# A change to a kernel

A Trainium2 kernel in raw Bass. Each change is traced through the code before it is run; then its result is given, and at the end why.

## The inputs

The reference program's inputs, by name, type and shape:

~~~text
L0_attn_a_x: float32 [8, 512, 128]
L0_attn_a_Wq: float32 [128, 128]
L0_attn_a_bq: float32 [128]
L0_attn_a_Wk: float32 [128, 128]
L0_attn_a_bk: float32 [128]
L0_attn_a_Wv: float32 [128, 128]
L0_attn_a_bv: float32 [128]
L0_attn_a_Wr: float32 [128, 512]
L0_attn_a_br: float32 [512]
L0_attn_a_Wo: float32 [128, 128]
L0_attn_a_bo: float32 [128]
L0_attn_b_W_qkv: float32 [768, 128]
L0_attn_b_W_proj: float32 [128, 256]
L0_attn_b_lambda_q1: float32 [8]
L0_attn_b_lambda_q2: float32 [8]
L0_attn_b_lambda_k1: float32 [8]
L0_attn_b_lambda_k2: float32 [8]
L0_ffn_Wg: float32 [128, 8]
L0_ffn_bg: float32 [8]
L0_ffn_W1: float32 [8, 128, 512]
L0_ffn_b1: float32 [8, 512]
L0_ffn_W2: float32 [8, 512, 128]
L0_ffn_b2: float32 [8, 128]
~~~

## The kernel

This version passes the check below. Parts that the changes do not touch are left out, as marked.

~~~python
from contextlib import ExitStack
import numpy as np
import concourse.bass as bass
from concourse import mybir
F32 = mybir.dt.float32
F16 = mybir.dt.float16
BF16 = mybir.dt.bfloat16
I32 = mybir.dt.int32
U32 = mybir.dt.uint32
ALU = mybir.AluOpType
ACT = mybir.ActivationFunctionType
AX = mybir.AxisListType.X
B = 8
S = 512
D = 128
T = B * S
NE = 8
FH = 512
FT = 4 * 7 + NE - 1
REG = 7 * S + 128
ROWW = 259
EPS = 1e-5
WEW = FH + 4 * D + D
BIAS = {"bv": (0, 128), "bo": (128, 128), "bg": (256, 8)}
BIASW = 3
NA, NBT = 6, 4
HLN = 6
DIRECT = 4
DIRECTS = 16 * 12
NB = 2 * B
NG = 4 * B + 8 * B
SCALE_A = float(1.0 / np.sqrt(40.0))
SCALE_B = float(8 ** -0.5)
SEGS = [(0, 3), (3, 8), (8, 14), (14, 16)]
NS = len(SEGS)
BLOCKS = [(k, t) for k, (lo, hi) in enumerate(SEGS) for t in range(4 * (hi - lo) + NE - 1)]
TAIL = [m for m, (k, t) in enumerate(BLOCKS) if k == NS - 1]
NM = len(BLOCKS)
M0 = TAIL[0]
OB = 0
RB = [1, 2, 3, 4, 5, 6, 7]
MOST = {"lead": 6, "score": 3, "smax": 4, "other": 3}
def first_of(b):
    return 4 * b if b < B else 4 * B + 8 * (b - B)
def batch_of(g):
    return g // 4 if g < 4 * B else B + (g - 4 * B) // 8
def end_of(b):
    return first_of(b + 1) - 1
def seg_of(b):
    return [k for k, (lo, hi) in enumerate(SEGS) if lo <= b < hi][0]
def closes(b):
    return b + 1 == SEGS[seg_of(b)][1]
def n_blocks(k):
    n = 4 * (SEGS[k][1] - SEGS[k][0]) + NE - 1
    return n - NE if k == NS - 1 else n
def tiles_of(b):
    n0 = NA * b if b < B else NA * B + NBT * (b - B)
    return range(n0, n0 + (NA if b < B else NBT))
def half_of_pair(g):
    return g < 4 * B and g % 2 == 0
def out_count(g):
    return (g + 1) // 2 if g < 4 * B else 2 * B + g - 4 * B + 1
def needs(g):
    gl, n0 = g - first_of(batch_of(g)), tiles_of(batch_of(g))[0]
    return (n0, n0 + 1, n0 + 2 + gl) if batch_of(g) < B else (n0 + gl // 4, n0 + 2 + gl // 4)
def v_count(b):
    return b + 1 if b < B else B + 2 * (b - B) + 2
def second_half(g):
    return g >= 4 * B and (g - 4 * B) % 8 >= 4
def added(g):
    return 0 if g < 4 * B else 4 * ((g - 4 * B) // 8) + max(0, (g - 4 * B) % 8 - 3)
def copied(sl):
    return DIRECTS if sl else 0
def first_column(n):
    return (n - 1 if n < 3 else n) if n < NA else n % NA
def put_count(n):
    return 48 * (n // HLN)
def quick0(b):
    return b < 2 or b == B
def quick1(b):
    return closes(b)
def tp_count(g):
    return copied(g % 4) + (32 * (g // 4) if g < 4 * B else 32 * (B - 1) + 16 * ((g - 4 * B) // 4 + 1))
AT_COUNT = [b + 1 if b < B else B + 2 * (b - B) + 2 for b in range(NB)]
GD = 17
RTN = 20
def weight_slot(m):
    if m < M0:
        return m % 7
    return f"t{m - M0}" if m < M0 + 5 else (m - 5) % 7
def weight_count(m):
    return 16 * sum(1 for o in range(m + 1) if weight_slot(o) == weight_slot(m))
def weight_before(m):
    old = [o for o in range(m) if weight_slot(o) == weight_slot(m)]
    return old[-1] if old else None
def x_sem(m):
    return (f"ldx{m % 6}", 16 * (m // 6 + 1)) if m < M0 else (f"ldxt{BLOCKS[m][1] % NE}", 16 * (BLOCKS[m][1] // NE + 1))
# ... lines 98 to 104 stand in the diff
    t, n = BLOCKS[m][1], n_blocks(NS - 1)
    return (f"sot{t}", 16) if t < n else ("sot", 16 * NE)
def ends_of_segment(k):
    ms = [m for m in range(NM) if BLOCKS[m][0] == k]
    return ms if k == NS - 1 else ms[-6:]
STAGES = {
    "smax": ("tensor", 0.216), "score": ("tensor", 0.216), "pv": ("tensor", 0.88), "mrow": ("tensor", 0.11), "oturn": ("tensor", 0.44),
    "hturn": ("tensor", 0.44), "feat": ("tensor", 0.86), "vproj": ("tensor", 1.1), "aturn": ("tensor", 0.44), "oproj": ("tensor", 1.1), "gturn": ("tensor", 0.44), "glogit": ("tensor", 0.92),
    "gplace": ("tensor", 0.21), "xturn": ("tensor", 0.11), "up": ("tensor", 0.89), "down": ("tensor", 0.89),
    "lead": ("tensor", 0.86), "lead_hi": ("scalar", 0.69), "lead_lo": ("vector", 0.75), "warm": ("tensor", 0.43),
    "rowmax": ("vector", 1.13), "normal": ("vector", 0.74), "join": ("gpsimd", 0.73), "split": ("gpsimd", 1.85), "ln_stats": ("vector", 1.3),
    "ln_apply": ("gpsimd", 3.14), "ln_apply_q": ("vector", 1.45), "columns": ("vector", 3.0),
    "resid": ("vector", 0.605),
    "gate_max": ("vector", 0.5), "gate_pick": ("vector", 0.3), "gate_slot": ("vector", 0.42), "route": ("vector", 0.47),
    "xcopy": ("scalar", 0.26), "plus_b2": ("vector", 0.35), "silu_b": ("vector", 0.605), "combine": ("vector", 0.27),
    "lambda_sums": ("vector", 0.5), "lambdas": ("vector", 0.3), "bias_parts": ("vector", 0.5),
    "expo": ("scalar", 0.49), "mcopy": ("scalar", 0.18), "ocopy": ("scalar", 0.49), "hcopy": ("scalar", 0.49), "raw": ("scalar", 0.5), "fhi": ("scalar", 0.585),
    "vcopy": ("scalar", 0.58), "b_hi": ("scalar", 1.05), "acopy": ("scalar", 0.49), "gcopy": ("scalar", 0.49),
    "gate_exp": ("scalar", 0.25), "silu_z": ("scalar", 0.48), "weigh": ("scalar", 0.265), "plus_p": ("gpsimd", 0.46), "mix": ("vector", 1.4), "wsum": ("tensor", 0.86), "silu_t": ("scalar", 0.49), "lambda_exp": ("scalar", 0.25),
    "index": ("gpsimd", 0.2), "ln_rstd": ("gpsimd", 1.36), "turned": ("gpsimd", 7.4), "silu_p": ("gpsimd", 2.64), "b_lo": ("gpsimd", 2.27), "scatter": ("gpsimd", 4.9), "send": ("gpsimd", 1.2),
    "xload": ("sync", 0.6), "setup": ("sync", 0.6), "put": ("sync", 1.8), "direct": ("sync", 3.6), "stack": ("sync", 1.2), "mput": ("sync", 0.6), "weights": ("sync", 1.1),
    "rows": ("sync", 1.1), "blank": ("sync", 0.6), "fill": ("sync", 9.0), "weights_b": ("sync", 0.6), "weights_p": ("sync", 0.6),
    "wload": ("sync", 1.0), "wstore": ("sync", 0.6),
}
TURN = 0.097
HOP = {"tensor": 0.21, "vector": 0.13, "scalar": 0.14, "gpsimd": 0.15, "sync": 0.05}
LANDS = {"direct": 2.5, "xload": 4.0, "setup": 3.0, "put": 5.5, "stack": 3.2, "mput": 2.0, "weights": 5.0, "rows": 4.2, "blank": 6.0, "weights_b": 4.0,
         "weights_p": 3.0, "wload": 14.0, "wstore": 8.0, "scatter": 4.0, "fill": 5.0, "send": 4.0}
FROM = [(19.77, 0.35), (33.0, 0.5), (82.0, 0.5), (100.00, 0.10)]
WEIGHT = {"tensor": 0.08, "vector": 0.0, "scalar": 0.0, "gpsimd": 0.0, "sync": 0.0}
def lands(stage, index, hop):
    if stage == "stack" and index[0] < 4 * B:
        return 7.0
    if stage == "put" and index[0] >= NA * B:
        return 2.6
    return LANDS.get(stage, hop)
MAIN = ("smax", "rowmax", "score", "expo", "pv")
ENGINES = ("tensor", "vector", "scalar", "gpsimd", "sync")
def schedule(ticks=False):
    clock = {"tensor": 0.0, "vector": 3.5, "scalar": 3.0, "gpsimd": 5.0, "sync": 1.8}
    order = {e: [] for e in ENGINES}
    ended, ring, marks = {}, {}, []
    rows_free, shape = [0.0] * 4, ["whole"]
    idle = {bank: 0.0 for bank in RB}
    holder = {bank: None for bank in RB}
    asked, blocked = {e: [] for e in ENGINES}, {}
    def after(*events):
        yield ("after", events)
    def do(rank, stage, *index, us=None, engine=None):
        yield from behind(stage, index)
        yield ("do", rank, stage, index, 0, us, engine)
    def fill_bank(rank, stage, *index, us=None):
        yield from behind(stage, index)
        yield ("do", rank, stage, index, 1, us, None)
    def fill_pair(rank, stage, *index):
        yield ("do", rank, stage, index, 2 if index[-1] % 4 < 3 else 1, None, None)
    def free_banks(n):
        best = None
        for bank in idle:
            if all(bank + i in idle for i in range(n)):
                parts = sum(1 for o in (bank - 1, bank + n) if o in idle)
                key = (max(idle[bank + i] for i in range(n)), parts, bank)
                if best is None or key < best:
                    best = key
        return best and (best[0], best[2], n)
    def find_banks(n, t, stage):
        kind = stage if stage in MOST else "other"
        held = sum(1 for bank in RB if bank not in idle and (holder[bank][0] if holder[bank][0] in MOST else "other") == kind)
        most = len(RB) if ("scored", (NG - 1,)) in ended else MOST[kind]
        if held >= most:
            return None
        pair, single = free_banks(2) if n == 2 and held + 2 <= most else None, free_banks(1)
        if single is None:
            return None
        if n == 2 and held > 1 and kind == "smax":
            return pair
        return pair if pair and pair[0] <= max(t, single[0]) else single
    def shape_of(stage, index):
        if stage in ("smax", "score") and index[0] >= 4 * B:
            return "rows"
# ... lines 185 to 189 left out
    def behind(stage, index):
        if stage in ("silu_b", "plus_b2", "silu_p", "silu_z", "combine", "weigh", "plus_p"):
            before = [m for m in range(index[0]) if on_pool(m) == on_pool(index[0])]
# ... lines 193 to 310 left out
    def setups():
        yield from do(-9, "bias_parts")
        ranks = (-9, -5, -4.9, -4.5, -4, -4, -1, 8, 8, 12)
        for i, n in enumerate((1, 4, 1, 1, 1, 1, 5, NS, 4, 2)):
# ... lines 315 to 432 left out
    def batch_ends():
        for b in range(NB):
# ... lines 435 to 468 left out
            if seg_of(b) == NS - 1:
# ... lines 470 to 479 left out
    def scattered(b, rank):
        yield from do(rank, "scatter", b)
        if closes(b) and seg_of(b) < NS - 1:
            yield from after(("route", (seg_of(b), 0)))
            yield from do(rank, "fill", seg_of(b))
    def rank_of(m):
        k, i = BLOCKS[m]
        return FROM[k][0] + FROM[k][1] * i
    def fetch_weights(ms):
        for m in ms:
            k, i = BLOCKS[m]
            rank = rank_of(m) - 1
            if k == NS - 1 and i < 5:
                rank = 60
                yield from after(("scored", (4 * B - 1,)))
            if k < NS - 1 or i >= NE:
                yield from after(("route", (k, 6)))
            yield from after(("wstore", (NE - 1,)))
            if weight_before(m) is not None:
                yield from after(("down", (weight_before(m),)))
            if k < NS - 1 and i > 2:
                yield ("behind", ("rows", (m - 3,)))
            yield from do(rank, "weights", m)
    def fetch_rows(ms):
        for m in ms:
            k, i = BLOCKS[m]
# ... lines 506 to 508 left out
            if k == NS - 1:
# ... lines 510 to 516 left out
            if k < NS - 1 or i >= NE:
                yield from after(("route", (k, 7)))
            yield from do(rank, "rows", m, us=0.46 if k == NS - 1 and i < NE else 1.1)
# ... lines 520 to 526 left out
    def expert(m):
        rank, tail = rank_of(m), BLOCKS[m][0] == NS - 1
        first, back_z = (M0, 6) if tail else (0, 2)
        if late(m):
# ... lines 531 to 545 left out
        if on_pool(m):
# ... lines 547 to 554 left out
        if on_pool(m):
# ... lines 556 to 663 left out
def build(nc, a):
    with ExitStack() as ctx:
# ... lines 666 to 720 left out
        WE = sb("WE", [128, 7, WEW], F32)
# ... lines 722 to 724 left out
        xs = [nc.dram_tensor(f"xs{i}", [NE * REG + 128, ROWW], F32, kind="Internal").ap() for i in range(NS)]
# ... lines 726 to 740 left out
            def wait_ge(self, name, value):
                if self.past.get(name, 0) < value:
                    self.eng.wait_ge(sem(name), value)
                    self.past[name] = value
# ... lines 745 to 751 left out
        def nth(m):
            return sum(1 for o in range(m + 1) if on_pool(o) == on_pool(m))
        def ready(what, m):
            return f"{what}{'p' if on_pool(m) else 'v'}", nth(m)
# ... lines 756 to 773 left out
        def freed(stage, *index):
            i = index[0]
            return {
# ... lines 777 to 787 left out
                "xturn": lambda: ("xt", i + 1),
                "wsum": lambda: ("mix", 2 * i + 1),
                "smax": lambda: ("mx", reduced[index]),
                "score": lambda: ("exp", scored[index]),
                "up": lambda: ("fz", nth(i)) if on_pool(i) else ("fsv", nth(i)),
                "down": lambda: ("fw", nth(i)) if on_pool(i) else ("fxv", nth(i)),
            }[stage]()
        def bank_of(stage, *index):
            return ring[stage, index][0][0], [freed(before[0], *before[1]) for _, before in ring[stage, index] if before]
        block = ctx.enter_context(nc.Block())
        @block.sync
        def _(eng):
            on = On(eng)
            def direct(g, w):
                on.wait_ge("split", 2 + g)
                if g > 1:
                    on.wait_ge("mr0", 16)
                for o in range(3):
                    i = 1 if o == 2 - w else 0
                    eng.dma_start(SA[96 + 8 * o:104 + 8 * o, g, w], HL[32 * g:32 * g + 32, 1 + w, i, :]).then_inc(sem(f"tp{g}"), 16)
                    eng.dma_start(SA[32 * o:32 * o + 32, g, w], HL[:, 2 + g, i, :]).then_inc(sem(f"tp{g}"), 16)
            def xload(b):
                on.wait_ge(f"scat{b % 4}", 64 * (b // 4))
                if b >= B:
                    for m in ends_of_segment(seg_of(b - B)):
                        on.wait_ge(*sent_sem(m))
                src = x_v if b < B else x2_v
                eng.dma_start(ROW[:, 4 * (b % 4):4 * (b % 4) + 4, 128:256], src[:, 4 * (b % B):4 * (b % B) + 4, :]).then_inc(
                    sem(f"ld_x{b % 4}"), 16)
            def put(n):
                i, done = n % HLN, sem(f"pw{n % HLN}")
                hi, lo = HL[:, i, 0, :], HL[:, i, 1, :]
                if n < NA * B:
                    b, x = n // NA, n % NA
                    on.wait_ge("split", n)
                    if b >= 3:
                        for sl in range(4):
                            on.wait_ge(f"tp{sl}", copied(sl) + 32 * (b - 2))
                    to = qka[b % 2]
                    if x < 2:
                        for o in range(3):
                            at = (384, 864)[x] + 32 * o
                            eng.dma_start(to[:, at:at + 32, :], lo if o == 2 - x else hi).then_inc(done, 16)
                    else:
                        high = HL[:, i, 0:1, :].broadcast_to([128, 2, 512])
                        eng.dma_start(to[x - 2, 0:256, :].rearrange("(o r) n -> r o n", o=2), high).then_inc(done, 16)
                        eng.dma_start(to[x - 2, 480:864, :].rearrange("(o r) n -> r o n", o=3)[:, 0:3:2, :], high).then_inc(done, 16)
                        low = HL[:, i, 1:2, :].broadcast_to([128, 2, 512])
                        eng.dma_start(to[x - 2, 256:960, :].rearrange("(o r) n -> r o n", o=2)[0:128], low).then_inc(done, 16)
                    return
                b, x = B + (n - NA * B) // NBT, (n - NA * B) % NBT
                on.wait_ge("bhi", (n - NA * B) // 2 + 1)
                on.wait_ge("blo", (n - NA * B) // 2 + 1)
                if b >= B + 2:
                    for sl in range(4):
                        on.wait_ge(f"tp{sl}", copied(sl) + 32 * (B - 1) + 32 * (b - 1 - B))
                w, s = x // 2, x % 2
                to = qkb[b % 2][4 * s:4 * s + 4, :, w, :].rearrange("g (j k) n -> (g j) k n", k=32)
                for o in range(3):
                    eng.dma_start(to[:, 8 * o:8 * o + 8, :], lo if o == 2 - w else hi).then_inc(done, 16)
            def stack(g):
                b, sl, gl = batch_of(g), g % 4, g - first_of(batch_of(g))
                on.wait_ge("st", scored_all[g - 4])
                for n in needs(g):
                    on.wait_ge(f"pw{n % HLN}", put_count(n))
                if b < B:
                    for w in range(2):
                        eng.dma_start(SA[0:120, sl, w].rearrange("p j n -> p (j n)"),
                                      qka[b % 2][gl, 480 * w:480 * w + 480, :].rearrange("(p j) n -> p (j n)", j=4)).then_inc(
                            sem(f"tp{sl}"), 16)
                else:
                    on.wait_ge("row24", 32)
                    eng.dma_start(SG[:, sl], qkb[b % 2][gl]).then_inc(sem(f"tp{sl}"), 16)
            def weights(m):
                k, t = BLOCKS[m]
                done = sem(f"ldw{weight_slot(m)}")
                w_ = block_place(m)[0]
                if k == NS - 1 and t < 5:
                    on.wait_ge("st", scored_all[4 * B - 1])
                on.wait_ge("wst0", 16)
                on.wait_ge("wst", 16 * (NE - 1))
                if weight_before(m) is not None:
                    on.wait_ge("fo", weight_before(m) + 1)
                if k == NS - 1 and t < NE:
                    eng.dma_start(w_, wx[128 * t:128 * t + 128, :]).then_inc(done, 16)
                    return
                on.wait_ge("rt", RTN * k + 18)
                at = FT + (t - NE if k == NS - 1 else t)
                v = eng.value_load(ri[0:1, k % 2, at:at + 1], min_val=0, max_val=(NE - 1) * 128)
                eng.dma_start(w_, wx[bass.ds(v, 128), :]).then_inc(done, 16)
            def wload(e):
                if e >= 2:
                    on.wait_ge("mix", 2 * (e - 2) + 2)
                if e >= 7:
                    on.wait_ge("wst0", 16)
                eng.dma_start(WE[:, e % 7, :], a["we"][128 * e:128 * e + 128, :]).then_inc(sem(f"wl{e % 2}"), 16)
                eng.dma_start(TH[:, e % 2, :], a["b1"][e].rearrange("(a n) -> a n", a=1).broadcast_to([128, FH])).then_inc(
                    sem(f"wl{e % 2}"), 16)
            def wstore(e):
                on.wait_ge("mix", 2 * e + 2)
                eng.dma_start(wx[128 * e:128 * e + 128, :], WE[:, e % 7, :]).then_inc(sem("wst" if e else "wst0"), 16)
            def rows(m):
                k, t = BLOCKS[m]
                x_ = block_place(m)[1]
                done, _ = x_sem(m)
                for b in range(max(SEGS[k][0], SEGS[k][1] - 4), SEGS[k][1]):
                    on.wait_ge(f"scat{b % 4}", 64 * (b // 4 + 1))
                if k == NS - 1:
                    on.wait_ge("st", scored_all[NG - 1])
                    on.wait_ge("blank", 16 * NE)
                    if t < NE:
                        eng.dma_start(x_, xs[k][REG * t:REG * t + 128, :]).then_inc(sem(done), 16)
                        return
                    on.wait_ge(*sent_sem(m - NE))
                else:
                    on.wait_ge("fill", 16 * NE * (k + 1))
                    if m >= 6:
                        on.wait_ge(*sent_sem(m - 6))
                on.wait_ge("pad", 16 * NS)
                on.wait_ge("rt", RTN * k + 20)
                at = t - NE if k == NS - 1 else t
                v = eng.value_load(ri[0:1, k % 2, at:at + 1], min_val=0, max_val=NE * REG)
                eng.dma_start(x_, xs[k][bass.ds(v, 128), :]).then_inc(sem(done), 16)
            def fill(k):
                on.wait_ge("rt", RTN * k + 2)
                for i in range(NE):
                    v = eng.value_load(ri[0:1, k % 2, 2 * FT + i:2 * FT + i + 1], min_val=i * REG, max_val=i * REG + 7 * S)
                    eng.dma_start(xs[k][bass.ds(v, 128), :], pad[:, :]).then_inc(sem("fill"), 16)
            def blank(i):
                k = NS - 1
                n = 4 * (SEGS[k][1] - SEGS[k][0])
                eng.dma_start(xs[k][i * REG:i * REG + 128 * n, :].rearrange("(t p) c -> p t c", p=128),
                              pad[:, :].rearrange("p (o c) -> p o c", o=1).broadcast_to([128, n, ROWW])).then_inc(sem("blank"), 16)
            def weights_b():
                on.wait_ge("pr", NA * B - 1)
                eng.dma_start(WA[:, 0:768], a["Wqkv"]).then_inc(sem("ld_wb"), 16)
            def weights_p():
                on.wait_ge("vp", B)
                on.wait_ge("op", B)
                eng.dma_start(WA[:, 768:1024].rearrange("p (c n) -> p c n", c=2), a["Wproj"]).then_inc(sem("ld_wp"), 16)
            def setup(i):
                if i in (0, 4, 5):
                    b = {0: 1, 4: 2, 5: 3}[i]
                    eng.dma_start(ROW[:, 4 * b:4 * b + 4, 128:256], x_v[:, 4 * b:4 * b + 4, :]).then_inc(sem(f"ld_x{b}"), 16)
                elif i == 1:
                    on.wait_ge("one", 2)
                    for sl in range(4):
                        eng.dma_start(SA[120:121, sl, 1].rearrange("p j n -> p (j n)"), one[0:4, 1, :]).then_inc(sem("row120"), 16)
                elif i == 2:
                    on.wait_ge("bs", 5)
                    eng.dma_start(bsd.rearrange("r (p c) -> p r c", p=128), bsp[:, :, :]).then_inc(sem("bsd"), 16)
                elif i == 3:
                    on.wait_ge("bsd", 16)
                    on.wait_ge("bz", 3)
                    eng.dma_start(BS[0:3, :], bsd).then_inc(sem("bsd"), 16)
                elif i == 6:
                    eng.dma_start(WG[:, :], a["Wg"]).then_inc(sem("ld_c"), 16)
                    eng.dma_start(CS[:, :, :], a["cs"]).then_inc(sem("ld_c"), 16)
                    eng.dma_start(c8[:, :], a["c8"]).then_inc(sem("ld_c"), 16)
                    eng.dma_start(e4[:, :], a["e4"]).then_inc(sem("ld_c"), 16)
                    eng.dma_start(tio[:, :], a["tio"]).then_inc(sem("ld_c"), 16)
                elif i == 7:
                    on.wait_ge("bz", 3)
                    for j in range(NS):
                        eng.dma_start(xs[j][NE * REG:NE * REG + 128, :], pad[:, :]).then_inc(sem("pad"), 16)
                elif i == 8:
# ... lines 954 to 961 left out
            eng.dma_start(FB[:, :], a["fb"]).then_inc(sem("ld_wa"), 16)
# ... lines 963 to 1281 left out
        def _(eng):
# ... lines 1283 to 1410 left out
            def route(k, i):
                b, tl, n, at = SEGS[k][1] - 1, k == NS - 1, n_blocks(k), RTN * k
# ... lines 1413 to 1469 left out
            def plus_b2(m):
# ... lines 1471 to 1473 left out
                eng.scalar_tensor_tensor(out=x_[:, 128:256], in0=w_[:, FH + 4 * D:WEW], scalar=x_[:, 256:257], in1=x_[:, 128:256],
                                         op0=ALU.mult, op1=ALU.add).then_inc(sem("fbp" if on_pool(m) else "fb"), 1)
# ... lines 1476 to 1480 left out
            def combine(m):
                x_ = block_place(m)[1]
                on.wait_ge("fo", m + 1)
                on.wait_ge("fb", nth(m))
# ... lines 1485 to 1515 left out
        def _(eng):
# ... lines 1517 to 1554 left out
            def b_lo(p):
                on.wait_ge("bhi", p + 1)
                for h in range(2):
                    hl = HL[:, (NA * B + 2 * p + h) % HLN, :, :]
                    lo = eng.tensor_tensor(hl[:, 1, :], RT[:, h, 0, :], hl[:, 0, :], ALU.subtract)
# ... lines 1560 to 1565 left out
            def scatter(b):
# ... lines 1567 to 1569 left out
                if k == NS - 1:
# ... lines 1571 to 1574 left out
            def silu_p(m):
                _, _, _, z, th = block_place(m)
                on.wait_ge("fth", m + 1)
                on.wait_ge("fz", nth(m))
                eng.tensor_tensor(th, th, z, ALU.mult).then_inc(sem("fq"), 1)
                on.wait_ge("fq", nth(m))
                eng.tensor_tensor(z, z, th, ALU.add).then_inc(sem("fsp"), 1)
            def plus_p(m):
                x_ = block_place(m)[1]
                on.wait_ge("fw", nth(m))
                on.wait_ge("fbp", nth(m))
                eng.tensor_tensor(x_[:, 128:256], x_[:, 128:256], x_[:, 0:128], ALU.add).then_inc(sem("fxp"), 1)
            def send(m):
                _, x_, _, _, _ = block_place(m)
                done, _ = sent_sem(m)
                dst = x2 if BLOCKS[m][0] < 2 else a["out"]
# ... lines 1591 to 1614 left out
            for k in range(2, NS):
# ... lines 1616 to 1626 left out
def kernel(**inputs):
# ... lines 1628 to 1641 left out
    fb = np.concatenate([by_row(i[pa + "bq"], 8), by_row(i[pa + "bk"], 8), by_row(i[pa + "br"], 32)]).reshape(NA, 128).T
# ... lines 1643 to 1654 left out
    fb = np.concatenate([fb, lb], axis=1)
    arrays = {
        "lw": lw, "x": i[pa + "x"].reshape(T, D), "Wq": wq, "Wk": wk, "Wv": i[pa + "Wv"], "Wr": wr, "fb": fb,
# ... lines 1658 to 1669 left out
~~~

## The check

Each version is built for the chip and then run in the instruction-level simulator with its race detector on. The run must end, and the outputs must be finite and agree with the reference within bounds. A version can fail by a data race, a semaphore race, a deadlock, NaN or inf, wrong values, a read of memory that it has not written, or a refusal by the build. The simulator fills memory that was never written with NaN and refuses most reads of bytes that still belong to an earlier tile.

## Change 1, to the kernel above

~~~diff
--- before.py
+++ after.py
@@ -98,7 +98,7 @@
 def late(m):
     return M0 - 12 <= m < M0
 def on_pool(m):
-    return 0 < BLOCKS[m][0] < NS - 1 and not late(m)
+    return 0 < BLOCKS[m][0] < NS - 1 and not late(m) and m % 3 != 2
 def sent_sem(m):
     if m < M0:
         return f"so{m % 6}", 16 * (m // 6 + 1)
~~~

### Trace

1. One hunk. `on_pool(m)` gains `and m % 3 != 2`. This moves some expert blocks from the GpSimd/ScalarE path (`silu_z`, `silu_p`, `weigh`, `plus_p`; semaphores `fz`, `fq`, `fsp`, `fw`, `fbp`, `fxp`) to the VectorE path (`silu_b`, `combine`; `fsv`, `fb`, `fxv`). It changes `nth`, `ready`, `freed`, `behind` and `expert`. No shape or allocation line changes.

2. Block numbering. `SEGS` gives 4·(hi−lo)+7 blocks: 19, 27, 31, 15. Segment 0 is m=0..18, segment 1 is 19..45, segment 2 is 46..76, and the tail is 77..91. So `M0`=77, `NM`=92, and `late` covers 65..76.
Before: pool blocks are 19..64, 46 of them. Vector blocks are 0..18 and 65..91.
After: m=20, 23, ..., 62 move to vector, 15 blocks. Pool keeps 19, 21, 22, 24, 25, ..., 61, 63, 64, 31 blocks.

3. Do the counts follow the new split? `nth(m)` counts blocks o ≤ m of the same kind.
- Pool: nth(19)=1, nth(21)=2, nth(22)=3, nth(64)=31.
- Vector: nth(18)=19, nth(20)=20, nth(23)=21, nth(62)=34, nth(65)=35, nth(91)=61.

`silu_p(21)` waits `fz`≥2 and `fq`≥2. Only pool blocks increment `fq`, so after 19 and 21 it stands at 2. `combine(20)` waits `fb`≥20. `plus_b2` increments `"fbp" if on_pool(m) else "fb"`, so blocks 0..18 and 20 give 20. `freed` gives `("fsv", 20)` for `up(20)` and `("fz", 2)` for `up(21)`. Every printed wait on a per-kind count is derived from `on_pool`, so the numbers agree.

4. Is each counted semaphore incremented in m order within its kind? `behind` takes, for `silu_b`, `plus_b2`, `silu_p`, `silu_z`, `combine`, `weigh` and `plus_p`, `before = [m for m in range(index[0]) if on_pool(m) == on_pool(index[0])]`. For m=23 the last entry is 20, and for m=21 it is 19. The use of `before` is left out, but the list itself recomputes for gaps. Each semaphore has one incrementing engine, and the Trainium skill's page "PSUM — Partial Sum Buffer" states that the ScalarE, VectorE and GpSimdE queues are strict FIFO. The Q7 caveat is met in `silu_p` by the `fq` wait between its two ops.

5. Counts across both kinds. `fo` (m+1, from `down`) and `fth` (m+1, from `silu_t`) come from stages that run for every block, one engine each. `weights(m)` waits `fo` ≥ `weight_before(m)+1`. Neither depends on the kind, and the order of `down` over m must already be global for these waits to hold.

6. Weight slot reuse: does the overwrite of `WE` slot m%7 wait for `plus_b2`'s read of `w_[:, FH + 4 * D:WEW]`? `weights(27)` reuses slot 6 of block 20 and waits only `fo`≥21, that is `down(20)`. The ordering of `plus_b2(20)` before `down(20)` sits in the tensor code, which is left out. On the vector path `silu_b(20)` and `plus_b2(20)` share a queue, and their relative position comes from the unprinted `expert` body. Vector blocks 0..11 already hand slots on in the same way (block 7 after block 0). The new element is only the mix of neighbours, so a race is possible here but not shown.

7. Row slot reuse. `rows(26)` waits `sent_sem(20)` = (`so2`, 16·4=64). That is the DMA completion of `send(20)`, one semaphore per slot m%6, independent of kind. `send(20)` must wait for `fxv` at 20, and `ready("fx", 20)` yields exactly `("fxv", 20)`. The wait line inside `send` is left out.

8. The z/th buffers. `back_z` is 2 below `M0`, so m and m−2 share a slot. With period 3, m and m−2 now often differ in kind: 22 (pool) follows 20 (vector), and 23 (vector) follows 21 (pool). A reuse wait written with the kind of m rather than of m−2 would name the wrong semaphore. `ready(what, m)` takes the kind from its own argument, so `ready(..., m-2)` gives the right pair. Both crossings already occur in the passing split: vector 17, 18 to pool 19, 20, and pool 63, 64 to vector 65, 66. A wait on `fo` would also be kind-free. The call sites are left out.

9. PSUM banks. `bank_of` returns `freed(...)` of the previous holder, by that holder's own index, so a bank last read by `combine(20)` is awaited on `fxv`≥20, and one read by `weigh(21)` on `fw`≥2. Interleaved holders stay guarded by bank.

10. Deadlock. `schedule` emits each engine's order from simulated dependencies, and for the stages named in step 4 `behind` chains only within a kind. Vector block 20 sits behind 18 and pool 21 behind 19, with no backward edge. The shifted timing reorders other stages and could expose an unmodelled wait, but no printed line shows one.

11. Weighing. No printed line gives a certain fault. The possible faults, in order, are a data race on the z/th slot or on `WE` in unprinted code, then a deadlock from the new order. The riskiest new access is the reuse of a slot or bank across kinds, such as 22 after 20. For a bank it is closed by `freed`, which takes semaphore and count from the earlier block's own `on_pool` and `nth`. The version is expected to pass.

Verdict before the run: it passes the check (chance of passing: 80 in 100).

### Result

The version failed with a data race.

~~~text
RaceCondition: Single-core race (core 0)
WRITE(WE) without proper synchronization with prior op READ(WE) which is DVE instruction #1891, but this WRITE is only synchronized with DVE instructions through #1890. The current op is SDMA packets on HWDGE queue of SP (qSPDynamicHW) engines 0,1,2,3,4,5,6,7,8,9,10,11,12,13,14,15 (#616 on engine 0).
Prior Instruction I-22267 : DVE TensorScalarPtr wait:S[ldw0]>=160 out=[dt.float32@X_set+905:[[1554, 128], [1, 128]]] in=[dt.float32@WE_set+1024:[[8064, 128], [1, 128]], dt.float32@X_set+1033:[[1554, 128], [1, 1]], dt.float32@X_set+905:[[1554, 128], [1, 128]]] op0=AluOpType.mult reverse0=False op1=AluOpType.add reverse1=False apply_transpose=False is_tensor_scalar_addr=False is_scalar_tensor_tensor=True is_tensor_tensor_scan=False negate_second_output=False  update:S[fbp]++1
Current Instruction I-3241 :  SP DMACopy out=[dt.float32@WE_set:[[8064, 128], [1, 1152]], R64[SP_bcreg0_lo:SP_bcreg0_hi]] in=[dt.float32@wx_set:R[SP_tmp_3239][[1152, 128], [1, 1152]], R64[SP_bcreg0_lo:SP_bcreg0_hi]] queue=qSPDynamicHW mode=Copy oob_is_err=True cce_op=AluOpType.bypass single_packet=False ant_dge_precooked=True  update:S[ldw0]+=16
~~~

## Trying a fix

The write of `WE` on the SP queue is ordered only through DVE #1890, while #1891 still reads it. #1891 is `plus_b2(63)`: its wait `ldw0`>=160 is `weight_count(63)` (blocks 0, 7, ..., 63), and it updates `fbp`. The write, updating `ldw0`, is therefore likely `weights(70)`, which waits `fo`>=64, the end of `down(63)`. On the pool path neither `silu_z` nor `silu_p` orders `plus_b2`. Step 6 suspected this wait, but at vector block 20. The `on_pool` line likely moved the Vector work whose order had covered the read. The overwrite needs the earlier block's own `fb` or `fbp` count, and the schedule needs the same edge. At `weights` this serves both kinds without delaying `down`.

~~~diff
--- before.py
+++ after.py
@@ -498,4 +498,5 @@
             if weight_before(m) is not None:
                 yield from after(("down", (weight_before(m),)))
+                yield from after(("plus_b2", (weight_before(m),)))
             if k < NS - 1 and i > 2:
                 yield ("behind", ("rows", (m - 3,)))
@@ -869,4 +870,5 @@
                 if weight_before(m) is not None:
                     on.wait_ge("fo", weight_before(m) + 1)
+                    on.wait_ge("fbp" if on_pool(weight_before(m)) else "fb", nth(weight_before(m)))
                 if k == NS - 1 and t < NE:
                     eng.dma_start(w_, wx[128 * t:128 * t + 128, :]).then_inc(done, 16)
~~~

For `weights(70)` the new wait is `fbp`>=30, which `plus_b2(63)` completes, so its read of `WE` precedes the overwrite. Both semaphores are raised only by `plus_b2`, in block order within each kind. The added schedule edge keeps the new wait from pointing forward, though it can shift the orders of other stages. A race in the left-out code for the z/th slots could still appear; a pass is more likely. Chance of passing: 82 in 100.

The patched version passed the check.

The run confirms the patch, which cures the fault; it was not run on a chip. The schedule edge is not proven necessary. "neither `silu_z` nor `silu_p` orders `plus_b2`" is shown for `silu_p`; `silu_z` is left out, so that half is a guess. That `plus_b2` alone raises both semaphores also rests on left-out lines.

## Why change 1 failed

The rule comes from the code: a load that overwrites a slot has to be ordered after each reader of that slot, and `fo` counts one reader, `down`. `plus_b2` is another, on VectorE, and in a pool block its count is joined in `plus_p`, not in a printed line before `down`.

Block 63 is a pool block in both versions, and the passing kernel has the same short wait. Its cover was likely indirect: `rows(69)` waits on `sent_sem(63)` on the same queue, and covers `weights(70)` when it is issued first. `fetch_weights` holds `weights(m)` only behind `rows(m - 3)`, here `rows(67)`, so a shifted schedule may remove that cover.

A chip is exposed too: the Trainium skill's page "Trainium Architecture — The Big Picture" states that engines synchronize only through semaphores, so block 63 could add another block's bias.

The trace in hindsight. Step 6 asked the right question, noted that `weights(27)` "waits only `fo`≥21", and let it go with "Vector blocks 0..11 already hand slots on in the same way". That rests on the passing code and tests only block 20, a vector block. It also left the order of `plus_b2` before `down` to the left-out tensor code; for block 63 that code supplied none. No step tested the weight slot of a pool block whose kind is unchanged but whose position in the queues moves.

The printed code pointed there. `STAGES` keeps `plus_b2` on "vector" for both kinds. `plus_p` waits `fw` and `fbp` separately, which suggests that `down` does not cover `plus_b2`. `fetch_weights` waits on `("down", ...)` and not on `plus_b2`.

"The new element is only the mix of neighbours" is false, since the schedule order can change as well. Step 11 leaves `WE` open: it closes only bank reuse by `freed`, and `weights` does not call it. The counts in steps 2, 3 and 7 recount correctly. The other data-race suspicion, on the z/th slots, is untouched by the repair, and the patched version passed in the simulator.

To carry over. When a change moves work between engines in a kernel whose queue order is computed by a schedule, list every reader of each reused slot, for blocks of both kinds, and check that the overwriting DMA waits on each reader's own semaphore, or on a count that is raised only after that reader has finished. A reader with neither may have been covered only by the old order.
